# A change to a kernel

A Trainium2 kernel in Tile for eight cores. Each change is traced through the code before it is run; then its result is given, and at the end why.

## The inputs

From the reference program:

~~~python
kernel_name = 'mk_adj_ffn_d1_adj_r2_437445'
~~~

The reference program's inputs, by name, type and shape, before any split over the cores:

~~~text
x: bfloat16 [2048, 512]
adj: bfloat16 [2048, 2048]
L0_gnn_W_seq: bfloat16 [512, 512]
L0_gnn_a1: bfloat16 [32]
L0_gnn_a2: bfloat16 [32]
L0_gnn_W_out: bfloat16 [512, 512]
L0_gnn_b_out: bfloat16 [512]
L0_ffn_gate: bfloat16 [8, 512]
L0_ffn_corr_bias: bfloat16 [8]
L0_ffn_w1: bfloat16 [8, 256, 256]
L0_ffn_w2: bfloat16 [8, 256, 256]
L0_ffn_fc1_w: bfloat16 [256, 512]
L0_ffn_fc2_w: bfloat16 [512, 256]
L0_ffn_up_w: bfloat16 [2048, 512]
L0_ffn_down_w: bfloat16 [512, 2048]
~~~

## The kernel

This version passes the check below. Parts that the changes do not touch are left out, as marked.

~~~python
import contextlib
import numpy as np
import ml_dtypes
import concourse.tile as tile
import concourse.bass as bass
from concourse import mybir
from concourse.libnrt import logical_to_physical_core_id, get_dma_mask_from_physical, PhysicalAddress
A = mybir.AluOpType
ACT = mybir.ActivationFunctionType
AX = mybir.AxisListType
bf = mybir.dt.bfloat16
hf = mybir.dt.float16
f32 = mybir.dt.float32
G = [list(range(8))]
ALL = ("core_a", "core_b", "hbm")
NA = 8
NV = 16 - NA
NP = 4
IT = [(0, 96), (96, 96), (192, 64)]
SLIM = 7.5
WLIM = 2.4
def input_shard_spec():
    return {
        "x": (ALL, None),
        "adj": (ALL, None),
        "L0_ffn_up_w": (ALL, None),
        "L0_ffn_down_w": (None, ALL),
        "L0_ffn_w1": (ALL, None, None),
        "L0_ffn_w2": (ALL, None, None),
        "L0_ffn_fc1_w": (ALL, None),
        "L0_ffn_fc2_w": (ALL, None),
    }
def _consts(nc):
# ... lines 34 to 54 left out
    idx[:] = np.tile(-np.arange(8) * 2.4e-7, 2)[None]
# ... lines 56 to 63 left out
def exact_attention(tc, ins, xall, ident, Em, hid):
    nc = tc.nc
    V, S, T = nc.vector, nc.scalar, nc.tensor
    pid = V.partition_id()
    with tc.sbuf_pool(name="ex1", bufs=1) as e1, tc.psum_pool(name="exp", bufs=1) as ep:
        adjn = e1.tile([128, 2048], bf, name="exadj")
        Wb = adjn[:].rearrange("p (k d) -> p k d", k=4)
        nc.sync.dma_start(out=Wb, in_=ins["L0_gnn_W_seq"].rearrange("(k p) d -> p k d", p=128))
        W = e1.tile([128, 4, 512], f32, name="exW")
        V.tensor_copy(out=W[:], in_=Wb)
        ab = e1.tile([128, 2, 32], bf, name="exab")
        for q, nm in enumerate(("L0_gnn_a1", "L0_gnn_a2")):
            nc.sync.dma_start(out=ab[:, q, :], in_=ins[nm].rearrange("(o d) -> o d", o=1).broadcast_to([128, 32]))
        af = e1.tile([128, 2, 32], f32, name="exaf")
        V.tensor_copy(out=af[:], in_=ab[:])
        idf = e1.tile([128, 128], f32, name="exid")
        V.tensor_copy(out=idf[:], in_=ident)
        Eh = e1.tile([16, 128], f32, name="exE")
        eps = e1.tile([128, 1], f32, name="exeps")
        V.memset(eps[:], 1e-5)
        seq = e1.tile([128, 16, 512], f32, name="exseq")
        s2T = e1.tile([16, 2048], f32, name="exs2T")
        sc = e1.tile([128, 2048], f32, name="exsc")
        one = e1.tile([128, 512], f32, name="exone")
        xn = e1.tile([128, 512], f32, name="exxn")
        xnT = e1.tile([128, 4, 128], f32, name="exxnT")
        st = e1.tile([128, 6], f32, name="exst")
        mv = e1.tile([128, 2], f32, name="exmv")
        rs = e1.tile([128, 1], f32, name="exrs")
        sn = e1.tile([128, 2, 16], f32, name="exsn")
        s1 = e1.tile([128, 256], f32, name="exs1")
        den = e1.tile([128, 1], f32, name="exden")
        sh = e1.tile([128, 16, 32], f32, name="exsh")
        src = e1.tile([128, 512], bf, name="exsrc")
        y = e1.tile([128, 512], f32, name="exy")
        pT = e1.tile([128, 4, 128], f32, name="expT")
        sj = e1.tile([16, 512], f32, name="exsj")
        o = e1.tile([128, 32], f32, name="exo")
        shv = sh[:].rearrange("p a b -> p (a b)")
        ps = ep.tile([128, 4, 128], f32, name="exps")
        po = ep.tile([128, 512], f32, name="expo")
# ... lines 105 to 132 left out
            V.tensor_scalar(out=adjn[:], in0=adjn[:], scalar1=-1.0, scalar2=None, op0=A.add)
            V.tensor_copy(out=Eh[:], in_=Em[:, bass.ds(h * 128, 128)])
            V.tensor_copy(out=den[:], in_=s1[:, bass.ds(pid * 32 + ih, 1)])
            V.tensor_copy(out=sh[:], in_=seq[:, :, bass.ds(h * 32, 32)])
            with tc.For_i(0, 4, 1) as c:
                V.tensor_copy(out=sj[:], in_=s2T[:, bass.ds(c * 512, 512)])
                T.matmul(po[:], lhsT=Eh[:], rhs=sj[:], start=True, stop=True)
                V.tensor_scalar(out=y[:], in0=po[:], scalar1=den[:, 0:1], scalar2=None, op0=A.add)
                V.scalar_tensor_tensor(out=sc[:, bass.ds(c * 512, 512)], in0=y[:], scalar=0.2, in1=y[:], op0=A.mult, op1=A.max)
            V.scalar_tensor_tensor(out=sc[:], in0=adjn[:], scalar=65500.0, in1=sc[:], op0=A.mult, op1=A.add)
            V.tensor_reduce(out=rs[:], in_=sc[:], axis=AX.X, op=A.max)
            V.tensor_scalar(out=rs[:], in0=rs[:], scalar1=-1.0, scalar2=None, op0=A.mult)
            S.activation(out=sc[:], in_=sc[:], func=ACT.Exp, bias=rs[:, 0:1], scale=1.0)
            V.tensor_reduce(out=rs[:], in_=sc[:], axis=AX.X, op=A.add)
            V.reciprocal(out=rs[:], in_=rs[:])
            V.memset(o[:], 0.0)
            with tc.For_i(0, 16, 1) as k:
                V.tensor_copy(out=y[:, 0:128], in_=sc[:, bass.ds(k * 128, 128)])
                V.tensor_copy(out=y[:, 128:160], in_=shv[:, bass.ds(k * 32, 32)])
                T.transpose(ps[:, 0, :], y[:, 0:128], idf[:])
                V.tensor_copy(out=pT[:, 0, :], in_=ps[:, 0, :])
                T.matmul(po[:, 0:32], lhsT=pT[:, 0, :], rhs=y[:, 128:160], start=True, stop=True)
                V.tensor_tensor(out=o[:], in0=o[:], in1=po[:, 0:32], op=A.add)
            V.tensor_scalar(out=hidv[:, bass.ds(ih * 32, 32)], in0=o[:], scalar1=rs[:, 0:1], scalar2=None, op0=A.mult)
def kernel(tc, ins, outs):
    nc = tc.nc
    V, S, P, T, Y = nc.vector, nc.scalar, nc.gpsimd, nc.tensor, nc.sync
    c_a, c_r, c_b, c_f0, c_f1, c_i = _consts(nc)
    c_f = [c_f0, c_f0, c_f1]
    with tc.sbuf_pool(name="w", bufs=1) as w:
        att_scope, pre_scope = contextlib.ExitStack(), contextlib.ExitStack()
        attp = att_scope.enter_context(tc.sbuf_pool(name="att", bufs=1))
        prep = pre_scope.enter_context(tc.sbuf_pool(name="presb", bufs=1))
        def wt(shape, dt, name):
            return w.tile(shape, dt, name=name)
        def wa(shape, dt, name):
            return attp.tile(shape, dt, name=name)
        def wp(shape, dt, name):
            return prep.tile(shape, dt, name=name)
        warm = wt([128, 512], bf, "warm")
        ca = wt([128, 256], bf, "ca")
        xt = wt([128, 2, 512], bf, "xt")
        Em = wt([16, 2048], bf, "Em")
        Wout = wt([128, 4, 512], bf, "Wout")
        bout = wt([1, 512], bf, "bout")
        cbias = wt([128, 8], bf, "cbias")
        negidx = wt([128, 16], f32, "negidx")
        ones = wt([128, 128], bf, "ones")
        epsc = wt([128, 1], f32, "epsc")
        identh = wt([128, 128], hf, "identh")
        B8 = wt([128, 8, 3328], bf, "B8")
        gT = wt([128, 4, 8], bf, "gT")
        xall = wt([128, 8, 2, 512], bf, "xall")
        xm1 = wt([128, 2, 512], f32, "xm1")
        hid = wt([128, 2, 512], hf, "hid")
        bad = wt([128, 4], f32, "bad")
        mw = wt([128, 2], f32, "mw")
        badh = wt([128, 1], bf, "badh")
        flag = wt([1, 1], mybir.dt.int32, "flag")
        Wseq = wp([128, 4, 512], bf, "Wseq")
        Rep = wp([32, 128], bf, "Rep")
        av = wp([32, 2], bf, "av")
        wn_up = wp([128, 2, 512], bf, "wn_up")
        wn_dn = wp([128, 4, 256], bf, "wn_dn")
        wn_1 = wp([128, 2, 256], bf, "wn_1")
        wn_2 = wp([128, 2, 256], bf, "wn_2")
        wn_f1 = wp([32, 512], bf, "wn_f1")
        wn_f2 = wp([64, 256], bf, "wn_f2")
        gate = wp([8, 512], bf, "gate")
        xT0 = wp([128, 4, 256], bf, "xT0")
        WT = wp([128, 4, 512], bf, "WT")
        cs = wp([128, 512], f32, "cs")
        rT = wp([16, 256], hf, "rT")
        rn = wp([128, 3, 16], hf, "rn")
        seq = [wp([128, 512], f32, f"seq{t}") for t in range(2)]
        At = [wa([n + 32, 2048], bf, f"At{k}") for k, (_, n) in enumerate(IT)]
        D = [wa([n + 32, NA * n], hf, f"D{k}") for k, (_, n) in enumerate(IT)]
        adjT = wa([128, 16, 256], bf, "adjT")
        VSl = [wa([128, 546], hf, f"VSl{t}") for t in range(2)]
        TVl = [wa([128, 33 * NA], hf, f"TVl{t}") for t in range(2)]
        VS8 = [wa([128, 8, 546], hf, f"VS8{t}") for t in range(2)]
        TV8 = [wa([128, 8, 33 * NA], hf, f"TV8{t}") for t in range(2)]
        Tn = wa([32, 256], bf, "Tn")
        Bl = wa([128, 3328], bf, "Bl")
        R = wa([128, NV, 256], hf, "R")
        ident = ca[:, 0:128]
        maskA = ca[:, 128:256].rearrange("p (k c) -> p k c", k=4)
        E = Em[:].rearrange("p (h c) -> p h c", h=16)
        manual = contextlib.ExitStack()
        manual.enter_context(tc.manual_schedule())
        with tc.psum_pool(name="pre", bufs=5) as pre, \
                tc.psum_pool(name="adp", bufs=3) as adp:
            dps = adp.tile([128, 512], f32, name="dps", tag="atp")
            def pt(shape, dt, name):
                return pre.tile(shape, dt, name=name, tag="pre")
            def idle(n, cols=512):
                for _ in range(n):
                    T.matmul(dps[:, 0:cols], lhsT=warm[:, 0:128], rhs=warm[:, 0:cols], start=True, stop=True)
            V.memset(warm[:], 0.0)
            S.dma_start(out=ca[:], in_=c_a[:, :])
            Y.dma_start(out=xt[:], in_=ins["x"].rearrange("(t p) d -> p t d", p=128))
            wsv = ins["L0_gnn_W_seq"].rearrange("(k p) d -> p k d", p=128)
            S.dma_start(out=Wseq[:, 0:2], in_=wsv[:, 0:2])
            Y.dma_start(out=Wseq[:, 2:4], in_=wsv[:, 2:4])
            S.preload_act_table_set("natural_log_exp_and_others")
            P.memset(epsc[:], 1e-5)
            P.dma_start(out=Rep[:], in_=c_r[:, :])
            P.dma_start(out=av[:, 0:1], in_=ins["L0_gnn_a1"].rearrange("(p o) -> p o", o=1))
            P.dma_start(out=av[:, 1:2], in_=ins["L0_gnn_a2"].rearrange("(p o) -> p o", o=1))
            P.memset(ones[:], 1.0)
            for k, (i0, n) in enumerate(IT):
                Y.dma_start(out=At[k][0:n, :], in_=ins["adj"][i0:i0 + n, :])
            Y.dma_start(out=Em[:], in_=c_b[:, :])
            for k, (i0, n) in enumerate(IT):
                Y.dma_start(out=D[k][n:n + 32, :], in_=c_f[k][:, :])
            Y.dma_start(out=wn_up[:], in_=ins["L0_ffn_up_w"].rearrange("(t p) d -> p t d", p=128))
            Y.dma_start(out=wn_dn[:], in_=ins["L0_ffn_down_w"].rearrange("(t p) f -> p t f", p=128))
            Y.dma_start(out=wn_1[:], in_=ins["L0_ffn_w1"][0].rearrange("(t p) f -> p t f", p=128))
            Y.dma_start(out=wn_2[:], in_=ins["L0_ffn_w2"][0].rearrange("(t p) f -> p t f", p=128))
            Y.dma_start(out=wn_f1[:], in_=ins["L0_ffn_fc1_w"][:, :])
            Y.dma_start(out=wn_f2[:], in_=ins["L0_ffn_fc2_w"][:, :])
            Y.dma_start(out=gate[:], in_=ins["L0_ffn_gate"][:, :])
            Y.dma_start(out=Wout[:], in_=ins["L0_gnn_W_out"].rearrange("(k p) d -> p k d", p=128))
            Y.dma_start(out=bout[:], in_=ins["L0_gnn_b_out"].rearrange("(o d) -> o d", o=1))
            Y.dma_start(out=cbias[:], in_=ins["L0_ffn_corr_bias"].rearrange("(o d) -> o d", o=1).broadcast_to([128, 8]))
            Y.dma_start(out=negidx[:], in_=c_i[:, :])
            coll = tc.collective(
                replica_groups=G,
                shared_outs=[a[n:n + 32, :] for a, (_, n) in zip(At, IT)] + [v[:] for v in VS8] + [v[:] for v in TV8] + [B8[:], xall[:]],
                sems=8,
            )
            cc = coll.__enter__()
            if True:
                V.tensor_copy(out=identh[:], in_=ident)
                V.memset(VSl[0][:, 545:546], 0.0)
                V.memset(VSl[1][:, 545:546], 0.0)
                st = [wp([128, 6], f32, f"st{t}") for t in range(2)]
                mv = [wp([128, 2], f32, f"mv{t}") for t in range(2)]
                nm = [wp([128, 1], f32, f"nm{t}") for t in range(2)]
                rs = [wp([128, 1], f32, f"rs{t}") for t in range(2)]
                idle(6)
                xps = [pt([128, 4, 128], bf, f"xtp{t}") for t in range(2)]
                for t in range(2):
                    for dt in range(4):
                        T.transpose(xps[t][:, dt, :], xt[:, t, dt * 128:(dt + 1) * 128], ident)
                    S.copy(out=xT0[:, :, t * 128:(t + 1) * 128], in_=xps[t][:])
                P.tensor_scalar(out=xm1[:], in0=xt[:], scalar1=-1.0, scalar2=None, op0=A.add)
                for t in range(2):
                    V.bn_stats(out=st[t][:], in_=xt[:, t, :])
                for t in range(2):
                    V.bn_aggr(out=mv[t][:], in_=st[t][:])
                for t in range(2):
                    V.tensor_scalar(out=nm[t][:], in0=mv[t][:, 0:1], scalar1=-1.0, scalar2=None, op0=A.mult)
                for t in range(2):
                    S.activation(out=rs[t][:], in_=mv[t][:, 1:2], func=ACT.Ln, bias=epsc[:, 0:1], scale=1.0)
                for t in range(2):
                    S.activation(out=rs[t][:], in_=rs[t][:], func=ACT.Exp, scale=-0.5)
                idle(4, 256)
                wps = [pt([128, 2, 512], bf, f"wtp{kk}") for kk in range(2)]
                for dt in range(4):
                    for kt in range(4):
                        T.transpose(wps[kt // 2][:, kt % 2, dt * 128:(dt + 1) * 128], Wseq[:, dt, kt * 128:(kt + 1) * 128], ident)
                arep = pt([128, 2], f32, "arep")
                T.matmul(arep[:], lhsT=Rep[:], rhs=av[:], start=True, stop=True)
                acol = wp([128, 2], f32, "acol")
                Ab = wp([128, 4, 32], bf, "Ab")
                S.copy(out=WT[:, 0, :], in_=wps[0][:, 0, :])
                V.tensor_copy(out=WT[:, 2, :], in_=wps[1][:, 0, :])
                S.copy(out=WT[:, 1, :], in_=wps[0][:, 1, :])
                V.tensor_copy(out=WT[:, 3, :], in_=wps[1][:, 1, :])
                V.tensor_copy(out=acol[:], in_=arep[:])
                for q in range(2):
                    V.tensor_scalar(out=Ab[:, :, q * 16:q * 16 + 16], in0=maskA[:, :, q * 16:q * 16 + 16], scalar1=acol[:, q:q + 1], scalar2=None, op0=A.mult)
                csp = pt([128, 512], f32, "csp")
                for dt in range(4):
                    T.matmul(csp[:], lhsT=ones[:], rhs=Wseq[:, dt, :], start=(dt == 0), stop=(dt == 3))
                S.copy(out=cs[:], in_=csp[:])
                sq = wp([128, 512], f32, "sq")
                cn = wp([128, 4], f32, "cn")
                for kt in range(3):
                    S.activation(out=sq[:], in_=WT[:, kt, :], func=ACT.Square, accum_out=cn[:, kt:kt + 1])
                idle(3, 256)
                wap = pt([128, 4, 32], f32, "wap")
                for dt in range(4):
                    for kt in range(4):
                        T.matmul(wap[:, dt, :], lhsT=WT[:, kt, dt * 128:(dt + 1) * 128], rhs=Ab[:, kt, :], start=(kt == 0), stop=(kt == 3))
                Wa = wp([128, 2, 4, 32], bf, "Wa")
                V.tensor_copy(out=Wa[:, 0], in_=wap[:])
                V.tensor_tensor(out=Wa[:, 1], in0=wap[:], in1=Wa[:, 0], op=A.subtract)
                sps = []
                def seq_mm(t):
                    sp = pt([128, 512], f32, f"sp{t}")
                    for dt in range(4):
                        T.matmul(sp[:], lhsT=xT0[:, dt, t * 128:(t + 1) * 128], rhs=Wseq[:, dt, :], start=(dt == 0), stop=(dt == 3))
                    sps.append(sp)
                seq_mm(0)
                cwp_ = pt([128, 32], f32, "cwp_")
                for q in range(2):
                    for dt in range(4):
                        T.matmul(cwp_[:], lhsT=ones[:], rhs=Wa[:, q, dt, :], start=(q + dt == 0), stop=(q + dt == 4))
                snp = pt([128, 2, 32], f32, "snp")
                for t in range(2):
                    for q in range(2):
                        for dt in range(4):
                            T.matmul(snp[:, t, :], lhsT=xT0[:, dt, t * 128:(t + 1) * 128], rhs=Wa[:, q, dt, :], start=(q + dt == 0), stop=(q + dt == 4))
                V.scalar_tensor_tensor(out=seq[0][:], in0=cs[:], scalar=nm[0][:, 0:1], in1=sps[0][:], op0=A.mult, op1=A.add)
                csa = wp([128, 32], f32, "csa")
                S.copy(out=csa[:], in_=cwp_[:])
                ss = [wp([128, 32], f32, f"ss{t}") for t in range(2)]
                tf = [wp([128, 16], f32, f"tf{t}") for t in range(2)]
                v2 = [wp([128, 16], f32, f"v2{t}") for t in range(2)]
                v2r = [wp([128, 16], f32, f"v2r{t}") for t in range(2)]
                rh = [wp([128, 16], hf, f"rh{t}") for t in range(2)]
                tb = [wp([128, 2, 16], bf, f"tb{t}") for t in range(2)]
                vsv = [v[:, 0:528].rearrange("p (h e) -> p h e", e=33) for v in VSl]
                for t in range(2):
                    V.scalar_tensor_tensor(out=ss[t][:], in0=csa[:], scalar=nm[t][:, 0:1], in1=snp[:, t, :], op0=A.mult, op1=A.add)
                for t in range(2):
                    V.tensor_scalar(out=ss[t][:], in0=ss[t][:], scalar1=rs[t][:, 0:1], scalar2=None, op0=A.mult)
                for t in range(2):
                    S.activation(out=tf[t][:], in_=ss[t][:, 16:32], func=ACT.Exp, scale=0.8)
                for t in range(2):
                    S.activation(out=v2[t][:], in_=ss[t][:, 16:32], func=ACT.Exp, scale=0.2)
                for t in range(2):
                    S.activation(out=VSl[t][:, 528:544], in_=ss[t][:, 16:32], func=ACT.Exp, scale=0.8)
                    S.activation(out=vsv[t][:, :, 32], in_=ss[t][:, 16:32], func=ACT.Exp, scale=0.2)
                for t in range(2):
                    S.activation(out=rh[t][:], in_=ss[t][:, 0:16], func=ACT.Exp, scale=-0.8)
                ap = []
                adj_todo = [(q, jj, k) for q in range(8) for jj in range(2) for k in range(3)]
                def adj_mm(n):
                    for _ in range(n):
                        q, jj, k = adj_todo.pop(0)
                        if len(ap) <= q:
                            ap.append(adp.tile([128, 2, 256], f32, name="atp", tag="atp"))
                            for _ in range(2 if q >= 6 else 0):
                                T.matmul(ap[q][:].rearrange("p a b -> p (a b)"), lhsT=warm[:, 0:128], rhs=warm[:], start=True, stop=True)
                        j, (i0, m) = q * 2 + jj, IT[k]
                        T.matmul(ap[q][:, jj, i0:i0 + m], lhsT=At[k][0:m, j * 128:(j + 1) * 128], rhs=ident[0:m, 0:m], start=True, stop=True)
                def adj_copy(q, eng):
                    eng(out=adjT[:, q * 2:q * 2 + 2, :], in_=ap[q][:])
                adj_mm(18)
                for t in range(2):
                    V.tensor_scalar(out=tb[t][:, 0], in0=tf[t][:], scalar1=-1.0, scalar2=None, op0=A.mult)
                tTp = pt([32, 256], bf, "tTp")
                for t in range(2):
                    V.scalar_tensor_tensor(out=tb[t][:, 1], in0=tf[t][:], scalar=-1.0, in1=tb[t][:, 0], op0=A.mult, op1=A.subtract)
                    T.transpose(tTp[:, t * 128:(t + 1) * 128], tb[t][:].rearrange("p a b -> p (a b)"), ident)
                V.tensor_scalar(out=v2r[0][:], in0=v2[0][:], scalar1=rs[0][:, 0:1], scalar2=None, op0=A.mult)
                S.copy(out=Tn[:], in_=tTp[:])
                inc_t = 0
                for k, (i0, n) in enumerate(IT):
                    inc_t += cc.remote_dma_broadcast_einops(
                        At[k][n:n + 32, :].rearrange("p (r f) -> p r f", r=8), Tn[:], remote_sem=cc.sems[0],
                        repeat="R p f -> S p R f")
                rTp = pt([16, 256], hf, "rTp")
                for t in range(2):
                    T.transpose(rTp[:, t * 128:(t + 1) * 128], rh[t][:], identh[:])
                S.copy(out=rT[:], in_=rTp[:])
                for q in range(3):
                    adj_copy(q, S.copy)
                seq_mm(1)
                adj_mm(18)
                inc = {}
                def values(t):
                    if t:
                        V.scalar_tensor_tensor(out=seq[1][:], in0=cs[:], scalar=nm[1][:, 0:1], in1=sps[1][:], op0=A.mult, op1=A.add)
                        V.tensor_scalar(out=v2r[1][:], in0=v2[1][:], scalar1=rs[1][:, 0:1], scalar2=None, op0=A.mult)
                    V.tensor_tensor(out=vsv[t][:, :, 0:32], in0=seq[t][:].rearrange("p (h e) -> p h e", e=32),
                                    in1=v2r[t][:, :, None].broadcast_to([128, 16, 32]), op=A.mult)
                    V.tensor_reduce(out=VSl[t][:, 544:545], in_=ss[t][:], axis=AX.X, op=A.max, apply_absolute_value=True)
                    inc[1 + t] = cc.remote_dma_broadcast_einops(VS8[t][:], VSl[t][:], remote_sem=cc.sems[1 + t], repeat="R p f -> S p R f")
                def weighted(t):
                    V.tensor_tensor(out=TVl[t][:].rearrange("p (h e) -> p h e", e=33), in0=vsv[t][:, 0:NA, :],
                                    in1=VSl[t][:, 528:528 + NA][:, :, None].broadcast_to([128, NA, 33]), op=A.mult)
                    inc[3 + t] = cc.remote_dma_broadcast_einops(TV8[t][:], TVl[t][:], remote_sem=cc.sems[3 + t], repeat="R p f -> S p R f")
                values(0)
                rp = pt([128, 3, 16], hf, "rp")
                for k, (i0, n) in enumerate(IT):
                    T.transpose(rp[0:n, k, :], rT[:, i0:i0 + n], identh[0:16, 0:16])
                for k, (i0, n) in enumerate(IT):
                    V.tensor_copy(out=rn[0:n, k, :], in_=rp[0:n, k, :])
                def diag(k, eng):
                    i0, n = IT[k]
                    eng.tensor_tensor(out=D[k][0:n, :].rearrange("p (h i) -> p h i", h=NA),
                                      in0=identh[0:n, None, 0:n].broadcast_to([n, NA, n]),
                                      in1=rn[0:n, k, 0:NA][:, :, None].broadcast_to([n, NA, n]), op=A.mult)
                diag(0, V)
                diag(1, P)
                for hh in range(0, NV, 2):
                    m = min(2, NV - hh)
                    ps = pt([128, 2, 256], f32, f"Rp{hh}")
                    for q in range(m):
                        T.matmul(ps[:, q, :], lhsT=E[:, NA + hh + q, :], rhs=rT[:], start=True, stop=True)
                    S.copy(out=R[:, hh:hh + m, :], in_=ps[:, 0:m, :])
                weighted(0)
                diag(2, P)
                adj_copy(3, S.copy)
                values(1)
                adj_mm(12)
                adj_copy(4, V.tensor_copy)
                adj_copy(5, S.copy)
                weighted(1)
                adj_copy(6, S.copy)
                adj_copy(7, V.tensor_copy)
                S.activation(out=sq[:], in_=WT[:, 3, :], func=ACT.Square, accum_out=cn[:, 3:4])
                cc.wait_inc(cc.sems[0], inc_t, acquire=[a[n:n + 32, :] for a, (_, n) in zip(At, IT)])
                cc.wait_inc(cc.sems[1], inc[1], acquire=[VS8[0][:]])
                cc.wait_inc(cc.sems[2], inc[2], acquire=[VS8[1][:]])
                cc.wait_inc(cc.sems[3], inc[3], acquire=[TV8[0][:]])
                cc.wait_inc(cc.sems[4], inc[4], acquire=[TV8[1][:]])
        with tc.psum_pool(name="acc", bufs=1, reuse_waits="tile") as accp, \
                tc.psum_pool(name="z", bufs=2, reuse_waits="tile") as zp, tc.psum_pool(name="wtr", bufs=1, reuse_waits="tile") as wtr, \
                tc.sbuf_pool(name="pb", bufs=2, reuse_waits="tile") as pb:
            acc = [accp.tile([128, 495], f32, name=f"acc{k}") for k in range(2)]
            accl = accp.tile([128, 3, 33], f32, name="accl")
            seen = set()
            def accum(it, h0, h1, lhsT, rhs):
                bank = 2 if h0 == 15 else it
                first = bank not in seen
                seen.add(bank)
                out = accl[:, it, :] if h0 == 15 else acc[it][:, h0 * 33:h1 * 33]
                T.matmul(out, lhsT=lhsT, rhs=rhs, start=first, stop=True, skip_group_check=True)
            def tr_block(pairs, n):
                ps = wtr.tile([128, 1024], bf, name="wtr")
                for (c0, src, kp) in pairs:
                    T.transpose(ps[:, c0:c0 + kp], src, ident[0:kp, 0:kp])
                return ps[:, 0:n]
            def weights(i):
                if i == 0:
                    return tr_block([(dt * 256 + ft * 128, wn_up[:, ft, dt * 128:(dt + 1) * 128], 128) for dt in range(4) for ft in range(2)], 1024)
                if i == 1:
                    return tr_block([(ft * 512 + dt * 128, wn_dn[:, dt, ft * 128:(ft + 1) * 128], 128) for dt in range(4) for ft in range(2)], 1024)
                if i == 2:
                    pr = [(lt * 256 + nt * 128, wn_1[:, nt, lt * 128:(lt + 1) * 128], 128) for nt in range(2) for lt in range(2)]
                    pr += [(512 + nt * 256 + lt * 128, wn_2[:, lt, nt * 128:(nt + 1) * 128], 128) for nt in range(2) for lt in range(2)]
                    return tr_block(pr, 1024)
                pr = [(dt * 32, wn_f1[:, dt * 128:(dt + 1) * 128], 32) for dt in range(4)]
                pr += [(128 + lt * 64, wn_f2[:, lt * 128:(lt + 1) * 128], 64) for lt in range(2)]
                pr += [(256 + dt * 8, gate[:, dt * 128:(dt + 1) * 128], 8) for dt in range(4)]
                return tr_block(pr, 288)
            order = [(t, r) for t in range(2) for r in range(8)]
            NS = len(order)
            lin = [(t, r, it) for t, r in order for it in range(2)]
            prev, late = None, None
            for n_ in range(NS):
                chunks = [[], [], []]
                if prev is not None:
                    pm_, tp, rp_ = prev
                    vec = [(it, h) for it in range(2) for h in range(NA + NP, 16)]
                    chunks = [vec, [(0, h) for h in range(NA)], [(1, h) for h in range(NA)] + [(it, h) for it in range(2) for h in range(NA, NA + NP)]]
                if n_ < NS:
                    t, r = order[n_]
                    jt = r * 2 + t
                    Pm = pb.tile([128, 16, 256], hf, name="Pm")
                    Q = pb.tile([128, NV, 256], hf, name="Q")
                    for hh in range(NV):
                        tcol = 528 + NA + hh
                        V.tensor_scalar(out=Q[:, hh, :], in0=R[:, hh, :], scalar1=VS8[t][:, r, tcol:tcol + 1], scalar2=None, op0=A.max)
                        if hh == 1 and late is not None:
                            late()
                        if hh == NP - 1:
                            P.tensor_tensor(out=Pm[:, NA:NA + NP, :], in0=Q[:, 0:NP, :], in1=adjT[:, jt, None, :].broadcast_to([128, NP, 256]), op=A.mult)
                    def late(Pm=Pm, Q=Q, jt=jt):
                        V.tensor_tensor(out=Pm[:, NA + NP:16, :], in0=Q[:, NP:, :], in1=adjT[:, jt, None, :].broadcast_to([128, NV - NP, 256]), op=A.mult)
                for k, (i0, n) in enumerate(IT):
                    if n_ < NS:
                        z = zp.tile([128, 1024], f32, name="z")
                        tot = NA * n
                        for c0 in range(0, tot, 512):
                            c1 = min(tot, c0 + 512)
                            T.matmul(z[:, c0:c1], lhsT=At[k][:, jt * 128:(jt + 1) * 128], rhs=D[k][:, c0:c1], start=True, stop=True)
                        S.activation(out=Pm[:, 0:NA, i0:i0 + n], in_=z[:, 0:tot].rearrange("p (h i) -> p h i", h=NA), func=ACT.Relu)
                    if prev is not None:
                        for it, h in chunks[k]:
                            accum(it, h, h + 1, pm_[:, h, it * 128:it * 128 + 128], VS8[tp][:, rp_, h * 33:(h + 1) * 33])
                    if n_ >= 3 and k < 2:
                        for _ in range(1 + (n_ >= 10 and k == 0)):
                            if lin:
                                tl, rl, it = lin.pop(0)
                                accum(it, 0, NA, adjT[:, rl * 2 + tl, it * 128:it * 128 + 128], TV8[tl][:, rl, :])
                if 1 <= n_ < 5:
                    wps = weights(n_ - 1)
                    if n_ < 4:
                        S.copy(out=Bl[:, (n_ - 1) * 1024:n_ * 1024], in_=wps)
                    else:
                        S.copy(out=Bl[:, 3072:3328], in_=wps[:, 0:256])
                        S.copy(out=gT[:].rearrange("p k e -> p (k e)"), in_=wps[:, 256:288])
                if n_ == 0:
                    inc_x = cc.remote_dma_broadcast_einops(
                        xall[:].rearrange("p r t d -> p r (t d)"), xt[:].rearrange("p t d -> p (t d)"), remote_sem=cc.sems[6], repeat="R p f -> S p R f")
                if n_ == 5:
                    inc_b = cc.remote_dma_broadcast_einops(B8[:], Bl[:], remote_sem=cc.sems[5], repeat="R p f -> S p R f")
                if n_ == 14:
                    rv = nc.values_load(flag[0:1, 0:1], min_val=0, max_val=1024)
                if n_ == 3:
                    for it in range(2):
                        for j in range(16):
                            T.matmul(accl[:, 2, 1 + it:2 + it], lhsT=adjT[:, j, it * 128:it * 128 + 128], rhs=ones[:, 0:1], start=False, stop=True, skip_group_check=True)
                if n_ == 6:
                    V.tensor_reduce(out=mw[:, 0:1], in_=cn[:], axis=AX.X, op=A.max)
                    V.tensor_scalar(out=bad[:, 2:3], in0=mw[:, 0:1], scalar1=WLIM, scalar2=None, op0=A.is_gt)
                    V.tensor_scalar(out=bad[:, 0:2], in0=accl[:, 2, 1:3], scalar1=0.5, scalar2=None, op0=A.is_lt)
                if n_ == 10:
                    sx = wt([128, 2], f32, "sx")
                    for tt in range(2):
                        V.tensor_reduce(out=sx[:, tt:tt + 1], in_=VS8[tt][:, :, 544], axis=AX.X, op=A.max)
                    V.tensor_scalar(out=mw[:], in0=sx[:], scalar1=SLIM, scalar2=None, op0=A.is_gt)
                    V.tensor_tensor(out=bad[:, 3:4], in0=mw[:, 0:1], in1=mw[:, 1:2], op=A.add)
                    V.tensor_reduce(out=mw[:, 0:1], in_=bad[:], axis=AX.X, op=A.add)
                    V.tensor_copy(out=badh[:], in_=mw[:, 0:1])
                if n_ == 11:
                    T.matmul(accl[0:1, 2, 0:1], lhsT=badh[:], rhs=ones[:, 0:1], start=False, stop=True, skip_group_check=True)
                if n_ == 12:
                    V.tensor_copy(out=flag[:], in_=accl[0:1, 2, 0:1])
                prev = (Pm, t, r)
            late()
            pm_, tp, rp_ = prev
            for it in range(2):
                for tl, rl, i2 in [l for l in lin if l[2] == it]:
                    accum(it, 0, NA, adjT[:, rl * 2 + tl, it * 128:it * 128 + 128], TV8[tl][:, rl, :])
                for h in list(range(NA + NP, 16)) + list(range(NA + NP)):
                    accum(it, h, h + 1, pm_[:, h, it * 128:it * 128 + 128], VS8[tp][:, rp_, h * 33:(h + 1) * 33])
            rc = [wt([128, 16], f32, f"rc{it}") for it in range(2)]
            for it in range(2):
                av_ = acc[it][:].rearrange("p (h e) -> p h e", e=33)
                V.reciprocal(out=rc[it][:, 15:16], in_=accl[:, it, 32:33])
                V.reciprocal(out=rc[it][:, 0:15], in_=av_[:, :, 32])
                hv = hid[:, it, :].rearrange("p (h e) -> p h e", e=32)
                V.tensor_scalar(out=hv[:, 15, :], in0=accl[:, it, 0:32], scalar1=rc[it][:, 15:16], scalar2=None, op0=A.mult)
                V.tensor_tensor(out=hv[:, 0:15, :], in0=av_[:, :, 0:32], in1=rc[it][:, 0:15, None].broadcast_to([128, 15, 32]), op=A.mult)
        manual.close()
        cc.wait_inc(cc.sems[5], inc_b, acquire=[B8[:]])
        cc.wait_inc(cc.sems[6], inc_x, acquire=[xall[:]])
        coll.__exit__(None, None, None)
        pre_scope.close()
        att_scope.close()
        with tc.If(rv > 0):
            exact_attention(tc, ins, xall, ident, Em, hid)
        postp = att_scope.enter_context(tc.sbuf_pool(name="postsb", bufs=1, reuse_waits="tile"))
        rot = att_scope.enter_context(tc.sbuf_pool(name="rot", bufs=3, reuse_waits="tile"))
        def wq(shape, dt, name):
            return postp.tile(shape, dt, name=name)
        x1 = wq([128, 2, 512], f32, "x1")
        xh = wq([128, 2, 512], hf, "xh")
        xl = wq([128, 2, 512], hf, "xl")
        xT = wq([128, 4, 256], hf, "xT")
        xlT = wq([128, 4, 256], hf, "xlT")
        hidT = wq([128, 4, 256], hf, "hidT")
        lat = wq([128, 2, 256], bf, "lat")
        hs = wq([128, 16, 256], bf, "hs")
        he = wq([128, 8, 2, 256], bf, "he")
        cwb = wq([128, 8, 256], bf, "cwb")
# ... lines 586 to 588 left out
        with tc.psum_pool(name="ptr", bufs=2, reuse_waits="tile") as ptr, tc.psum_pool(name="ppw", bufs=2, reuse_waits="tile") as ppw, \
                tc.psum_pool(name="pup", bufs=3, reuse_waits="tile") as pup, tc.psum_pool(name="psm", bufs=1, reuse_waits="tile") as psm, \
                tc.manual_schedule(engines={mybir.EngineType.PE, mybir.EngineType.Activation, mybir.EngineType.DVE, mybir.EngineType.Pool}):
            dp2 = psm.tile([128, 512], f32, name="dps2", tag="sm")
            def idle(n, cols=256):
                for _ in range(n):
                    T.matmul(dp2[:, 0:cols], lhsT=warm[:, 0:128], rhs=warm[:, 0:cols], start=True, stop=True)
            pw = [ppw.tile([128, 512], f32, name="pw", tag="pw") for _ in range(2)]
            ex = [rot.tile([128, 512], f32, name="ex") for _ in range(2)]
# ... lines 598 to 602 left out
            for t in range(2):
                ps = ptr.tile([128, 4, 128], hf, name="tr", tag="tr")
                for k in range(4):
                    T.transpose(ps[:, k, :], hid[:, t, k * 128:(k + 1) * 128], identh[:])
                (V.tensor_copy if t else S.copy)(out=hidT[:, :, t * 128:(t + 1) * 128], in_=ps[:])
            idle(3)
            for t in range(2):
# ... lines 610 to 612 left out
            for k in range(4):
                P.tensor_copy(out=f1T[:, k, :].rearrange("p (r l) -> p r l", r=8), in_=B8[:, :, 3072 + k * 32:3072 + k * 32 + 32])
            def residual(t, part):
                if part == 0:
                    V.scalar_tensor_tensor(out=ex[t][:], in0=ex[t][:], scalar=1.0, in1=xm1[:, t, :], op0=A.min, op1=A.add)
                elif part == 1:
                    V.scalar_tensor_tensor(out=x1[:, t, :], in0=pw[t][:], scalar=0.0, in1=ex[t][:], op0=A.max, op1=A.add)
                elif part == 2:
                    V.bn_stats(out=st[t][:], in_=x1[:, t, :])
                    V.bn_aggr(out=mv[t][:], in_=st[t][:])
                    S.activation(out=rs[t][:], in_=mv[t][:, 1:2], func=ACT.Ln, bias=epsc[:, 0:1], scale=1.0)
                    S.activation(out=rs[t][:], in_=rs[t][:], func=ACT.Exp, scale=-0.5)
                else:
                    V.tensor_scalar(out=xh[:, t, :], in0=x1[:, t, :], scalar1=mv[t][:, 0:1], scalar2=rs[t][:, 0:1], op0=A.subtract, op1=A.mult)
            def x_transpose(t):
                ps = ptr.tile([128, 4, 128], hf, name="tr", tag="tr")
                for k in range(4):
                    T.transpose(ps[:, k, :], xh[:, t, k * 128:(k + 1) * 128], identh[:])
                S.copy(out=xT[:, :, t * 128:(t + 1) * 128], in_=ps[:])
# ... lines 632 to 644 left out
            for t in range(2):
                xf = rot.tile([128, 512], f32, name="xf")
                P.tensor_scalar(out=xf[:], in0=x1[:, t, :], scalar1=mv[t][:, 0:1], scalar2=rs[t][:, 0:1], op0=A.subtract, op1=A.mult)
                P.tensor_tensor(out=xl[:, t, :], in0=xf[:], in1=xh[:, t, :], op=A.subtract)
            lp = pup.tile([128, 2, 256], f32, name="up", tag="up")
# ... lines 650 to 653 left out
            def up_group(m):
                ps = pup.tile([128, 2, 256], f32, name="up", tag="up")
                for ft in range(2):
                    for k in range(4):
                        T.matmul(ps[:, ft, :], lhsT=B8[:, m, k * 256 + ft * 128:k * 256 + ft * 128 + 128], rhs=xT[:, k, :], start=(k == 0), stop=(k == 3))
                ru = rot.tile([128, 512], bf, name="ru")
                S.activation(out=ru[:], in_=ps[:].rearrange("p a b -> p (a b)"), func=ACT.Relu)
                V.tensor_tensor(out=hs[:, 2 * m:2 * m + 2, :].rearrange("p a b -> p (a b)"), in0=ru[:], in1=ru[:], op=A.mult)
            def expert_up(e):
                ps = pup.tile([128, 2, 256], f32, name="up", tag="up")
                for nt in range(2):
                    for lt in range(2):
                        T.matmul(ps[:, nt, :], lhsT=B8[:, e, 2048 + lt * 256 + nt * 128:2048 + lt * 256 + nt * 128 + 128], rhs=lat[:, lt, :], start=(lt == 0), stop=(lt == 1))
                ru = rot.tile([128, 2, 256], bf, name="ru2")
                S.activation(out=ru[:], in_=ps[:], func=ACT.Relu)
                V.tensor_tensor(out=he[:, e, :, :], in0=ru[:], in1=ru[:], op=A.mult)
            lgp = psm.tile([128, 2, 8], f32, name="lgp", tag="sm")
            for m in range(4):
                up_group(m)
            for t in range(2):
                ps = ptr.tile([128, 4, 128], hf, name="tr", tag="tr")
# ... lines 675 to 678 left out
            for t in range(2):
                for k in range(4):
                    T.matmul(lgp[:, t, :], lhsT=xT[:, k, t * 128:(t + 1) * 128], rhs=gT[:, k, :], start=(k == 0), stop=False)
                for k in range(4):
                    T.matmul(lgp[:, t, :], lhsT=xlT[:, k, t * 128:(t + 1) * 128], rhs=gT[:, k, :], start=False, stop=(k == 3))
            def routing_steps(result):
                def sm(shape, name, dt=f32):
                    return wq(shape, dt, name)
                en = sm([128, 16], "en")
# ... lines 688 to 758 left out
                yield
                result.append(cw)
            got = []
            routing = routing_steps(got)
# ... lines 763 to 775 left out
            cps = [ppw.tile([128, 256], f32, name="pw", tag="pw") for lt in range(2)]
            def weigh(e2):
                ps = ptr.tile([128, 2, 256], f32, name="cwbp", tag="tr")
                for q in range(2):
                    T.matmul(ps[:, q, :], lhsT=E[0:8, e2 * 2 + q, :], rhs=cwT[:], start=True, stop=True)
                S.copy(out=cwb[:, e2 * 2:e2 * 2 + 2, :], in_=ps[:])
                for q in range(2):
                    e = e2 * 2 + q
                    V.tensor_tensor(out=he[:, e], in0=he[:, e], in1=cwb[:, e, None, :].broadcast_to([128, 2, 256]), op=A.mult)
            def expert_down(e):
                for lt in range(2):
                    for nt in range(2):
                        T.matmul(cps[lt][:], lhsT=B8[:, e, 2560 + nt * 256 + lt * 128:2560 + nt * 256 + lt * 128 + 128], rhs=he[:, e, nt, :],
                                 start=(e == 0 and nt == 0), stop=(e == 7 and nt == 1))
            pieces = [(0, 0, 512), (1, 0, 256), (1, 256, 384), (1, 384, 512)]
            ops = {}
            def shared_down(i, m0, m1):
                t, d0, d1 = pieces[i]
                if i not in ops:
                    ops[i] = pup.tile([128, 512], f32, name="up", tag="up")
                for m in range(m0, m1):
                    c = 1024 + (m % 2) * 512
                    T.matmul(ops[i][:, 0:d1 - d0], lhsT=hs[:, m, t * 128:(t + 1) * 128], rhs=B8[:, m // 2, c + d0:c + d1], start=(m == 0), stop=False)
            shared_down(0, 0, 16)
            cwp = psm.tile([8, 2, 128], bf, name="cwp", tag="sm")
# ... lines 801 to 817 left out
            with tc.collective(replica_groups=G, shared_outs=[xall[:]], sems=4) as c2:
                for i, (t, d0, d1) in enumerate(pieces):
                    n = d1 - d0
                    shared_down(i, {0: 16, 1: 8}.get(i, 0), 16)
                    ps = ops[i]
                    for lt in range(2):
                        T.matmul(ps[:, 0:n].rearrange("p (r c) -> p r c", c=64), lhsT=comb[:, lt, t * 128:(t + 1) * 128],
                                 rhs=B8[:, d0 // 64:d1 // 64, 3200 + lt * 64:3200 + lt * 64 + 64], start=False, stop=(lt == 1))
                    V.tensor_tensor(out=ob[:, t, d0:d1], in0=ps[:, 0:n], in1=x1[:, t, d0:d1], op=A.add)
                    for arm in tc.SwitchCoreId([mybir.EngineType.Pool], n=128):
                        r = arm.logical % 8
                        root = logical_to_physical_core_id(arm.logical - r, 0, trn_type="TRN2")
                        pa = PhysicalAddress.from_phys(root)
                        mask = get_dma_mask_from_physical(arm.pa.phys, root)
                        c2.remote_dma(out_ap=xall[:, r, t, d0:d1], in_ap=ob[:, t, d0:d1], remote_sem=c2.sems[i], pid=pa.pnc, routing_id=pa.rid, dma_engine_mask=mask)
                        if r == 0:
                            c2.wait_inc(c2.sems[i], total, acquire=[xall[:, :, t, d0:d1]])
                    Y.dma_start(out=outs[0].rearrange("(r t p) d -> p t r d", p=128, r=8, t=2)[:, t, :, d0:d1], in_=xall[:, :, t, d0:d1])
        att_scope.close()
~~~

## The check

Each version is built for the chip and then run in the instruction-level simulator with its race detector on. The run must end, and the outputs must be finite and agree with the reference within bounds. A version can fail by a data race, a semaphore race, a deadlock, NaN or inf, wrong values, a read of memory that it has not written, or a refusal by the build. The simulator fills memory that was never written with NaN and refuses most reads of bytes that still belong to an earlier tile. Tile gives a tile its slot at its first write; tiles of one tag take their slots in the order in which the code first writes them, while other ready work may be reordered; a deadlock over slots is found when the kernel is built.

## Change 1, to the kernel above

~~~diff
--- before.py
+++ after.py
@@ -320,11 +320,12 @@
                 V.tensor_copy(out=Wa[:, 0], in_=wap[:])
                 V.tensor_tensor(out=Wa[:, 1], in0=wap[:], in1=Wa[:, 0], op=A.subtract)
                 sps = []
-                def seq_mm(t):
-                    sp = pt([128, 512], f32, f"sp{t}")
-                    for dt in range(4):
+                def seq_mm(t, d0=0, d1=4):
+                    if d0 == 0:
+                        sps.append(pt([128, 512], f32, f"sp{t}"))
+                    sp = sps[t]
+                    for dt in range(d0, d1):
                         T.matmul(sp[:], lhsT=xT0[:, dt, t * 128:(t + 1) * 128], rhs=Wseq[:, dt, :], start=(dt == 0), stop=(dt == 3))
-                    sps.append(sp)
                 seq_mm(0)
                 cwp_ = pt([128, 32], f32, "cwp_")
                 for q in range(2):
@@ -335,6 +336,7 @@
                     for q in range(2):
                         for dt in range(4):
                             T.matmul(snp[:, t, :], lhsT=xT0[:, dt, t * 128:(t + 1) * 128], rhs=Wa[:, q, dt, :], start=(q + dt == 0), stop=(q + dt == 4))
+                seq_mm(1, 0, 2)
                 V.scalar_tensor_tensor(out=seq[0][:], in0=cs[:], scalar=nm[0][:, 0:1], in1=sps[0][:], op0=A.mult, op1=A.add)
                 csa = wp([128, 32], f32, "csa")
                 S.copy(out=csa[:], in_=cwp_[:])
@@ -365,13 +367,13 @@
                         q, jj, k = adj_todo.pop(0)
                         if len(ap) <= q:
                             ap.append(adp.tile([128, 2, 256], f32, name="atp", tag="atp"))
-                            for _ in range(2 if q >= 6 else 0):
+                            for _ in range({4: 1, 6: 2, 7: 2}.get(q, 0)):
                                 T.matmul(ap[q][:].rearrange("p a b -> p (a b)"), lhsT=warm[:, 0:128], rhs=warm[:], start=True, stop=True)
                         j, (i0, m) = q * 2 + jj, IT[k]
                         T.matmul(ap[q][:, jj, i0:i0 + m], lhsT=At[k][0:m, j * 128:(j + 1) * 128], rhs=ident[0:m, 0:m], start=True, stop=True)
                 def adj_copy(q, eng):
                     eng(out=adjT[:, q * 2:q * 2 + 2, :], in_=ap[q][:])
-                adj_mm(18)
+                adj_mm(15)
                 for t in range(2):
                     V.tensor_scalar(out=tb[t][:, 0], in0=tf[t][:], scalar1=-1.0, scalar2=None, op0=A.mult)
                 tTp = pt([32, 256], bf, "tTp")
@@ -391,8 +393,8 @@
                 S.copy(out=rT[:], in_=rTp[:])
                 for q in range(3):
                     adj_copy(q, S.copy)
-                seq_mm(1)
-                adj_mm(18)
+                seq_mm(1, 2, 4)
+                adj_mm(21)
                 inc = {}
                 def values(t):
                     if t:
~~~

### Trace

1. The diff, hunk by hunk.
 - Hunk 1: `seq_mm(t)` becomes `seq_mm(t, d0=0, d1=4)`. The tile `sp{t}` (pool `pre`, tag `pre`) is made when `d0 == 0` and appended to `sps` before its matmuls.
 - Hunk 2: `seq_mm(1, 0, 2)` is added after the `snp` matmuls, writing the `sp1` bank.
 - Hunk 3: the warm-up count of the `atp` tiles goes from 2 for q>=6 to `{4: 1, 6: 2, 7: 2}`. The first `adj_mm(18)` becomes `adj_mm(15)`, which touches the `ap` tiles (pool `adp`, tag `atp`).
 - Hunk 4: `seq_mm(1)` and `adj_mm(18)` become `seq_mm(1, 2, 4)` and `adj_mm(21)`, both after the three `adj_copy(q, S.copy)`.

2. Hunk 1, indices. `seq_mm(0)` has d0=0, so `sps` becomes [sp0] and dt runs 0..3, with start at 0 and stop at 3. `seq_mm(1, 0, 2)` appends sp1 as `sps[1]` and runs dt=0 (start) and dt=1. `seq_mm(1, 2, 4)` appends nothing, takes `sps[1]`, and runs dt=2 and dt=3 (stop). The four dt products each appear once. `sps[0]` and `sps[1]` are the tiles that the two `V.scalar_tensor_tensor` lines read, and the read of `sps[1]` is in `values(1)`, after dt=3. The operands `xT0` and `Wseq` were complete before `seq_mm(0)`. Indices and sources hold.

3. Does another group's start clear sp1's bits while its group is open? Between dt=1 and dt=2 the PE issues the `adj_mm` matmuls and the `tTp` and `rTp` transposes. The Trainium skill (PSUM page) says that `first_mm` clears bits over the one 2 KiB bank it writes. `sp1` is [128,512] f32, exactly 2 KiB, so its slot is a bank of its own. `ap` tiles live in `adp`; `tTp` and `rTp` are other live tiles of `pre`. The pools take 5 + 3 = 8 banks, as before. The partial sum stays intact.

4. Do the `pre` slots form a cycle with sp1 moved earlier? The tile order is xtp0, xtp1, wtp0, wtp1, arep, csp, wap, sp0, cwp_, snp, then sp1 (11th), tTp, rTp, rp, Rp0, Rp2, Rp4, Rp6. Taking the stricter case of strict rotation over five slots:
 - sp1 follows csp, whose reader is `S.copy(out=cs[:], ...)`, earlier in the code.
 - tTp follows wap, read by the two `Wa` lines, earlier.
 - rTp follows sp0, read by the `seq[0]` line, which needs only `seq_mm(0)`, `cs` and `nm`.
 - rp follows cwp_, read by the `csa` copy.
 - Rp0 follows snp, read by the `ss` lines.
 - Rp2 follows sp1, read by the `seq[1]` line in `values(1)`, which is later in the text than Rp2.

5. The last of these is the only one that looks backward. Vector's work before that `seq[1]` line is `values(0)`, the `rn` copies, `diag(0, V)` and the multiply of `weighted(0)`. The `rn` copies wait for the `rp` transposes, which precede the Rp loop on PE. `weighted(0)` reads `vsv[0]` and `VSl[0]`. The `seq[1]` line itself waits for `seq_mm(1, 2, 4)`, also before the Rp loop on PE. None of these waits on an Rp tile, so PE stalls at Rp2 until Vector catches up, and no cycle closes.

6. Hunk 3, the trips of `adj_todo`. The list is ordered q, then jj in 0..1, then k in 0..2, so six entries per q, 48 in all. The calls now pop 15 + 21 + 12 = 48, against 18 + 18 + 12 = 48 before. After the second call 36 are gone either way (q 0..5 complete), so the later copies of q=4..7 find their tiles as before.

7. First call, by hand:
 - Pops 0..5: q=0, `ap[0]` made, columns [0,96), [96,192), [192,256) of both jj halves written.
 - Pops 6..11: q=1, the same for `ap[1]`.
 - Pops 12, 13, 14: q=2, jj=0, k=0..2. `ap[2]` is made at pop 12 and its half `ap[2][:, 0, 0:256]` is filled.
 The call stops there. Entries (2,1,0), (2,1,1) and (2,1,2), which write `ap[2][:, 1, :]`, stay in the list.

8. Is the other half of `ap[2]` written before it is read? The next reader is `for q in range(3): adj_copy(q, S.copy)`, and `adj_copy` is `eng(out=adjT[:, q * 2:q * 2 + 2, :], in_=ap[q][:])`. At q=2 it reads the whole of `ap[2]`, both halves, 512 fp32 columns. The three missing matmuls are popped first by `adj_mm(21)`, which the code issues after this copy loop. Program order makes the copy a reader and those matmuls later writers, so Tile has them wait for the copy rather than the copy wait for them.

9. Could a warm-up matmul have covered that half? The new line is `{4: 1, 6: 2, 7: 2}.get(q, 0)`, which gives 0 for q=2. No warm-up writes `ap[2]`. The whole-tile warm-ups for q=4, 6 and 7 each come before their tile's own matmuls, which overwrite with start=True, and read `warm`, set by `V.memset(warm[:], 0.0)`; those are harmless.

10. What do the bytes of `ap[2][:, 1, :]` hold at the copy? Tag `atp` has three slots and the tiles come in the order dps, ap0, ap1, ap2. No `ap` tile can have been released while its copy has yet to run, so ap2 takes the slot of `dps`. That bank's columns 256 to 511 hold what the `idle` matmuls left, zeros by value, belonging to the earlier tile `dps`. Nothing written under the name `ap[2]` covers them. The check refuses such a read, whatever the value.

11. Would the slots of `atp` deadlock before that? ap2 waits only for the last idle matmul on `dps`, earlier on PE. ap3 waits for the copy of ap0, ap4 for that of ap1, and ap5 for the copy of ap2 and for its three late matmuls, which precede ap5 on PE. Each of these is met, so building does not stop on a slot cycle.

12. Hunk 4, the effect on data if the read were let through. `adjT[:, 5, :]` would take the old zeros of the idle matmuls, and no later `adj_copy` rewrites it: the remaining calls are q=3..7. The adjacency block j=5 would be lost from the attention and from the row-count test. This is a second consequence of the same fault and is met after the read.

13. Weighing. The split of `seq_mm` and the slot order of `pre` hold; the extra warm-up at q=4 is harmless. The cut from 18 to 15 leaves `adj_copy(2, S.copy)` reading a half of `ap[2]` that has no write yet, on every schedule, since program order puts the writers after the reader. The forecast is a refusal at that Scalar copy for reading an earlier tile's bytes; wrong values from a zero block would only follow if the read were allowed.

Verdict before the run: it reads memory that it has not written, or goes out of bounds (chance of passing: 3 in 100).

### Result

The version read memory that it had not written, or went out of bounds.

~~~text
concourse.bass_interp.WorkerFailure: Worker process crashed during simulation: 1 (exit code 1), 2 (exit code 1), 3 (exit code 1), 4 (exit code 1), 5 (exit code 1), 6 (exit code 1), 7 (exit code 1), 8 (exit code 1)
Worker 1 raised RuntimeError: Attempt to read data for psum tensor atp_383 (id: 15) accessed memory that's potentially conflicting with
- dps_166 (line 225, id: 1)
(The other workers' errors are in this exception's `raised`, and on stderr.)
~~~

## Trying a fix

Steps 8 to 10 found this: `atp_383` (id 15) is `ap[2]`, whose unwritten half still belongs to `dps_166` (line 225, id 1). The last three q=2 matmuls must precede its copy, so `adj_mm(21)` is split as 3 + 18.

~~~diff
--- before.py
+++ after.py
@@ -392,8 +392,9 @@
                     T.transpose(rTp[:, t * 128:(t + 1) * 128], rh[t][:], identh[:])
                 S.copy(out=rT[:], in_=rTp[:])
+                adj_mm(3)
                 for q in range(3):
                     adj_copy(q, S.copy)
                 seq_mm(1, 2, 4)
-                adj_mm(21)
+                adj_mm(18)
                 inc = {}
                 def values(t):
~~~

Pops 15 to 17 now fill `ap[2][:, 1, :]` before the copy loop, and 15 + 3 + 18 + 12 is still 48. These three matmuls need no new slot, and ap5 still follows the copy of ap2. The early `sp1` keeps its own bank. The remaining risk is a fault that the crash hid, such as a wait around `sp1` and the Rp tiles; step 5 finds no cycle there, and the failing version did build. Chance of passing: 93 in 100.

The patched version passed the check.

The pass confirms that `ap[2]` is whole before `adj_copy(2, S.copy)` and that no fault hidden by the crash stops the simulated run; the patched version was not run on a chip. The patch cures the fault and keeps 15 pops ahead of the `tTp` transposes. It gives up only the place of three matmuls after the copy loop. Copies q=3 to 7 already follow their tiles' last pops, so no other place needs mending.

## Why change 1 failed

A read takes only what program order has written before it. A matmul issued later waits for the read and cannot supply its bytes. The order comes from the code, and the refusal of an earlier tile's bytes comes from the check. Before the change, the first call `adj_mm(18)` completed q=0 to 2, six pops each, ahead of the three copies.

A chip would be harmed (not run): the copy would put the stale zeros of `idle` into `adjT[:, 5, :]`, which no later copy rewrites.

The trace in hindsight. The cause was reached: steps 7, 8 and 10 decided it, and they hold. Step 12's lost block j=5 is the same fault's consequence and was not run. That step says too much in having the block lost from the attention: heads 0 to 7 would still get the `ACT.Relu` part of it, whose matmul reads `At[k]` and not `adjT`. The pass of the patched version, which keeps the split `seq_mm` and the extra warm-up at q=4, settles for the checker the doubts of steps 3 to 5 and 9. The slot argument of steps 4 and 5 assumed strict rotation in tag `pre`, as step 4 said. No step rested on left-out lines.

To carry over. When a change moves work between batches that pop from one shared list, run the pops up to each reader and check that every part of the tile it reads is already written, not only that the total is unchanged.
